# A change to a kernel

A Trainium2 kernel in Tile for eight cores. Each change is traced through the code before it is run; then its result is given, and at the end why.

## The inputs

From the reference program:

~~~python
kernel_name = 'mk_vit_tower_cls_d1_tok_img1024_r4_0a2d14'
~~~

The reference program's inputs, by name, type and shape, before any split over the cores:

~~~text
x: bfloat16 [64, 3, 96, 96]
cls_tok: bfloat16 [1, 1, 256]
L0_tok_W: bfloat16 [256, 768]
L0_tok_b: bfloat16 [256]
L0_attn_W_key: bfloat16 [256, 256]
L0_attn_W_query: bfloat16 [256, 256]
L0_attn_W_value: bfloat16 [256, 256]
L0_attn_W_proj: bfloat16 [256, 256]
L0_ffn_weight: bfloat16 [256, 256]
L0_ffn_bias: bfloat16 [256]
~~~

## The kernel

This version passes the check below.

~~~python
import contextlib
import ml_dtypes
import numpy as np
from concourse import bass_isa
import concourse.tile as tile
from concourse import mybir
from concourse import replica_groups as rg
F32 = mybir.dt.float32
BF16 = mybir.dt.bfloat16
OP = mybir.AluOpType
ACT = mybir.ActivationFunctionType
AX = mybir.AxisListType
REDMAX = bass_isa.ReduceOp.max
GROUPS = [list(range(8))]
T = 37
NT = 8 * T
H = NT // 2
U = 99
def input_shard_spec():
    return {"x": (("core_a", "core_b", "hbm"), None, None, None)}
def _consts():
    import jax.numpy as jnp
    d = 128
    w = jnp.power(10000.0 * jnp.ones(d, dtype=jnp.float32), 2.0 * jnp.arange(d, dtype=jnp.float32) / d)
    pos = np.asarray(jnp.stack([jnp.sin(w), jnp.cos(w)], axis=1).reshape(-1), dtype=np.float32)
    pos = np.concatenate([pos - pos.mean(), pos.mean(keepdims=True)])
    hi = pos.astype(ml_dtypes.bfloat16)
    lo = (pos - hi.astype(np.float32)).astype(ml_dtypes.bfloat16)
    cls = (np.arange(NT) % T) == 0
    ind = np.stack([~cls / 256.0, cls / 256.0, ~cls * 1.0, ~cls * 1.0]).astype(ml_dtypes.bfloat16)
    return np.stack([hi, lo]), ind
def _peer(arm):
    me = arm.logical
    root = rg.logical_to_physical_core_id(me - me % 8, arm.node_id_4)
    peer = rg.CoreAddress.from_physical(root)
    mask = rg.get_dma_mask_from_physical(arm.pa.phys, root)
    return peer.pnc, peer.rid, mask
def kernel(tc: tile.TileContext, ins: dict, outs: list) -> None:
    nc = tc.nc
    cpos, cind = _consts()
    cdram = (nc.inline_tensor(cpos, name="kpos"), nc.inline_tensor(cind, name="kind"))
    with tc.sbuf_pool(name="sb", bufs=1) as sb, tc.psum_pool(name="ps", bufs=1) as pool:
        n = [0]
        def ps(shape, dt, name, bank):
            n[0] += 1
            return pool.tile(shape, dt, name=f"{name}_{n[0]}", tag=f"{name}_{n[0]}", offset=2048 * bank)
        every = sb.tile([128, 32], F32, name="every")
        G = sb.tile([U, 7, 3, 256], BF16, name="G")
        every2 = sb.tile([128, 24], F32, name="every2")
        G2 = sb.tile([U, 8, 768], BF16, name="G2")
        with tc.manual_schedule(), contextlib.ExitStack() as stack:
            def collective():
                return stack.enter_context(tc.collective(replica_groups=GROUPS, shared_outs=[every[:], G[:], every2[:], G2[:]], sems=6))
            _main(tc, nc, ins, outs[0], cdram, sb, ps, every, G, every2, G2, collective)
def _main(tc, nc, ins, out, cdram, sb, ps, every, G, every2, G2, collective):
    v, s, g, pe, sy = nc.vector, nc.scalar, nc.gpsimd, nc.tensor, nc.sync
    x = ins["x"]
    W = sb.tile([128, 2, 768], BF16, name="W")
    xs = sb.tile([96, 3, 768], BF16, name="xs")
    def load_x(eng, c):
        eng.dma_start(out=xs[:, c, :], in_=x[:, c, :, :].rearrange("n h w -> n (h w)").rearrange("n (k f) -> n k f", f=768))
    def wtile(name):
        return sb.tile([128, 2, 256], BF16, name="t_" + name)
    wn = {}
    def load_w(eng, name):
        t = sb.tile([128, 2, 256], BF16, name="n_" + name)
        eng.dma_start(out=t[:], in_=ins[name][:, :].rearrange("(h p) c -> p h c", p=128))
        wn[name] = t
    s.preload_act_table_set("natural_log_exp_and_others")
    sy.dma_start(out=W[:], in_=ins["L0_tok_W"][:, :].rearrange("(h p) d -> p h d", p=128))
    load_x(s, 0)
    load_x(sy, 1)
    load_x(s, 2)
    wkT, wqT, wvT = wtile("wk"), wtile("wq"), wtile("wv")
    def load_t(eng, t, name):
        eng.dma_start_transpose(out=t[:], in_=ins[name][:, :])
    load_w(sy, "L0_ffn_weight")
    load_t(sy, wkT, "L0_attn_W_key")
    load_w(sy, "L0_attn_W_proj")
    load_t(sy, wqT, "L0_attn_W_query")
    load_t(sy, wvT, "L0_attn_W_value")
    ind = sb.tile([4, NT], BF16, name="ind")
    crow = sb.tile([4, 257], BF16, name="crow")
    s.dma_start(out=crow[2:4], in_=cdram[0][:, :])
    s.dma_start(out=ind[:], in_=cdram[1][:, :])
    warm = sb.tile([128, 512], BF16, name="warm")
    v.memset(warm[:], 0.0)
    identf = sb.tile([128, 128], F32, name="identf")
    v.memset(identf[:], 0.0)
    rb = sb.tile([2, 256], BF16, name="rb")
    mb = sb.tile([2, 256], BF16, name="mb")
    v.memset(mb[:], 1.0)
    g.dma_start(out=rb[0:1], in_=ins["L0_tok_b"][:].rearrange("(o c) -> o c", o=1))
    g.dma_start(out=rb[1:2], in_=ins["cls_tok"][0, :, :])
    g.affine_select(out=identf[:], in_=identf[:], pattern=[[1, 128]], compare_op=OP.not_equal, fill=1.0, base=0, channel_multiplier=-1)
    g.dma_start(out=mb[1:2], in_=ins["L0_ffn_bias"][:].rearrange("(o c) -> o c", o=1))
    pwarm = ps([128, 512], F32, "pwarm", 7)
    for _ in range(7):
        pe.matmul(pwarm[:], warm[:, 0:128], warm[:], start=True, stop=True)
    cmat = sb.tile([128, 2, 256], BF16, name="cmat")
    v.memset(cmat[:], -1.0 / 256.0)
    ones = sb.tile([128, 128], BF16, name="ones")
    v.memset(ones[:], 1.0 / 256.0)
    ident = sb.tile([128, 128], BF16, name="ident")
    v.tensor_copy(out=ident[:], in_=identf[:])
    for kt in range(2):
        v.tensor_scalar(out=cmat[:, kt, kt * 128 : kt * 128 + 128], in0=identf[:], scalar1=-1.0 / 256.0, scalar2=None, op0=OP.add)
    par = sb.tile([128, 2], F32, name="par")
    for r in range(2):
        v.tensor_reduce(out=par[:, r : r + 1], in_=identf[:].rearrange("p (h r d) -> p r h d", r=2, d=16)[:, r], axis=AX.XY, op=OP.add)
    epsc = sb.tile([128, 1], F32, name="epsc")
    sel = sb.tile([128, 2, 64], BF16, name="sel")
    mrow = sb.tile([128, 8, T], BF16, name="mrow")
    onesblk = sb.tile([128, 32], BF16, name="onesblk")
    vblk = sb.tile([128, 8, 8, 32], BF16, name="vblk")
    dT = sb.tile([128, 2, 300], BF16, name="dT")
    sq = sb.tile([128, 2, NT], BF16, name="sq")
    xn = [sb.tile([128, 2, H + 27], BF16, name=f"xn{i}") for i in range(2)]
    km = [sb.tile([128, 2, 4, 2, 64], BF16, name=f"km{i}") for i in range(2)]
    qT = [sb.tile([128, 2, H], BF16, name=f"qT{i}") for i in range(2)]
    OT = sb.tile([128, 300, 2], BF16, name="OT")
    mean = sb.tile([2, 300], BF16, name="mean")
    xq = sb.tile([128, 3, 2, 100], BF16, name="xq")
    am = sb.tile([128, 4], F32, name="am")
    span = sb.tile([128, 6], F32, name="span")
    wa0 = sb.tile([128, 1], F32, name="wa0")
    wa = sb.tile([128, 4], F32, name="wa")
    g.memset(epsc[:], 1e-5)
    g.memset(mrow[:], 0.0)
    g.affine_select(out=mrow[:], in_=mrow[:], pattern=[[0, 8], [1, T]], compare_op=OP.is_ge, fill=-1e30, base=0, channel_multiplier=-1)
    def pool_rest():
        for r in range(2):
            g.tensor_copy(out=sel[:, r, :], in_=identf[:, 0:64])
        for i in range(2):
            g.memset(xn[i][:, :, H:], 0.0)
            g.memset(km[i][:].rearrange("p h n r k -> p (h n r) k")[:, :, T:64], 0.0)
        g.memset(dT[:, :, NT:], 0.0)
        g.memset(OT[:, NT:], 0.0)
        g.memset(mean[:], 1.0)
        g.memset(am[:], 1.0)
        g.memset(span[:], 0.0)
        g.memset(onesblk[:], 0.0)
        g.memset(onesblk[0:64, 0:16], 2.0**-8)
        g.memset(onesblk[64:128, 16:32], 2.0**-8)
        g.partition_all_reduce(wa[:, 0:1], wa0[:], channels=128, reduce_op=REDMAX)
        g.memset(vblk[:], 0.0)
    xr = sb.tile([96, 3, 6, 128], BF16, name="xr")
    xT = sb.tile([128, 3, 6, 96], BF16, name="xT")
    wT = sb.tile([128, 6, 256], BF16, name="wT")
    Wv = W[:].rearrange("p h (a k c) -> p h c a k", a=2, c=3)
    def copy(eng, dst, src):
        eng.copy(out=dst, in_=src) if eng is s else eng.tensor_copy(out=dst, in_=src)
    def reorder(c):
        v.tensor_copy(
            out=xr[:, c].rearrange("p w (h q) -> p w h q", h=8),
            in_=xs[:, c, :].rearrange("p (h w q) -> p w h q", h=8, w=6),
        )
    def xprep(c, eng):
        px = ps([128, 6, 96], BF16, "px", 4 + c)
        for w in range(6):
            pe.transpose(out=px[:, w, :], in_=xr[:, c, w], identity=ident[0:96, 0:96])
        copy(eng, xT[:, c], px[:])
    wpm = sb.tile([128, 8], BF16, name="wpm")
    nm = sb.tile([128, 6], F32, name="nm")
    def wmeans():
        p = ps([128, 6], F32, "pcw", 0)
        for q in range(6):
            for kt in range(2):
                pe.matmul(p[:, q : q + 1], Wv[:, kt, q // 2, q % 2, :], ones[:, 0:1], start=(kt == 0), stop=(kt == 1))
        return p
    pws = {}
    def wprep(c):
        pw = ps([128, 2, 256], BF16, "pw", 1 + c)
        for a in range(2):
            for kt in range(2):
                pe.transpose(out=pw[:, a, kt * 128 : kt * 128 + 128], in_=Wv[:, kt, c, a, :], identity=ident[:])
        pws[c] = pw
    def wcopy(q, eng):
        if eng is s:
            s.activation(out=wT[:, q, :], in_=pws[q // 2][:, q % 2], func=ACT.Identity, bias=nm[:, q : q + 1])
        else:
            v.tensor_scalar(out=wT[:, q, :], in0=pws[q // 2][:, q % 2], scalar1=nm[:, q : q + 1], scalar2=None, op0=OP.add)
    def tpose(t, name, bank):
        p = ps([128, 2, 256], BF16, "p_" + name, bank)
        for kt in range(2):
            for hf in range(2):
                pe.transpose(out=p[:, kt, hf * 128 : hf * 128 + 128], in_=t[:, hf, kt * 128 : kt * 128 + 128], identity=ident[:])
        return p
    wpc = wtile("wpc")
    wn_f = wn["L0_ffn_weight"]
    msum = sb.tile([2, 1], F32, name="msum")
    def patch(c, dst, lhs, nh):
        for a in range(2):
            q = 2 * c + a
            rhs = xT[:, c].rearrange("p w (nh a) -> p a nh w", a=2)[:, a, nh]
            for d, l in zip(dst, lhs(q)):
                pe.matmul(d, l, rhs, start=False, stop=(q == 5), skip_group_check=True)
    def inner(p):
        return p.rearrange("p (n t) -> p n t", t=T)[:, :, 1:T]
    pcw = wmeans()
    reorder(0)
    wprep(0)
    v.tensor_scalar(out=nm[:], in0=pcw[:], scalar1=-1.0, scalar2=None, op0=OP.mult)
    v.tensor_copy(out=wpm[:, 2:8], in_=pcw[:])
    wcopy(0, s)
    wcopy(1, s)
    reorder(1)
    reorder(2)
    v.tensor_reduce(out=msum[:], in_=rb[:], axis=AX.X, op=OP.add)
    xprep(0, v)
    v.tensor_scalar(out=crow[0:2, 0:256], in0=rb[:], scalar1=256.0, scalar2=msum[:], op0=OP.mult, op1=OP.subtract)
    v.tensor_copy(out=crow[0:2, 256:257], in_=msum[:])
    wprep(1)
    wcopy(2, s)
    wcopy(3, s)
    xprep(1, v)
    wprep(2)
    wcopy(4, s)
    wcopy(5, s)
    xprep(2, v)
    v.tensor_reduce(out=wa0[:], in_=wn_f[:], axis=AX.XY, op=OP.max, apply_absolute_value=True)
    pool_rest()
    cc = collective()
    wp = wn["L0_attn_W_proj"]
    cut = (slice(0, H), slice(H, NT))
    rs = sb.tile([128, NT], F32, name="rs")
    pd = [ps([128, 2, 256], F32, "pd", i) for i in range(2)]
    def patch_d(c, i):
        dst = [inner(pd[i][:, hf, 0:H]) for hf in range(2)]
        patch(c, dst, lambda q: [wT[:, q, hf * 128 : hf * 128 + 128] for hf in range(2)], slice(24 * i, 24 * i + 24))
    def rows(dst, lhs, c, first):
        pe.matmul(dst, lhs, ind[:, c], start=first, stop=False, skip_group_check=True)
    def rows_d(i):
        for hf in range(2):
            rows(pd[i][:, hf, 0:H], crow[:, hf * 128 : hf * 128 + 128], cut[i], hf == 0)
    pvar = {}
    def square1(i):
        if i == 0:
            s.activation(out=sq[:, :, cut[i]], in_=pd[i][:, :, 0:H], func=ACT.Square)
        else:
            v.tensor_tensor(out=sq[:, :, cut[i]], in0=dT[:, :, cut[i]], in1=dT[:, :, cut[i]], op=OP.mult)
    def variance(i, bank):
        pvar[i] = ps([128, 512], F32, "pvar", bank)
        for kt in range(2):
            pe.matmul(pvar[i][:, 0:H], ones[:], sq[:, kt, cut[i]], start=(kt == 0), stop=(kt == 1))
    def rstd(i):
        s.activation(out=rs[:, cut[i]], in_=pvar[i][:, 0:H], func=ACT.Ln, bias=epsc[:])
        s.activation(out=rs[:, cut[i]], in_=rs[:, cut[i]], func=ACT.Exp, scale=-0.5)
    def rowsave(i, eng):
        copy(eng, dT[:, :, cut[i]], pd[i][:, :, 0:H])
    def normal(i):
        c = cut[i]
        v.tensor_tensor(out=xn[i][:, :, 0:H], in0=dT[:, :, c], in1=rs[:, c].rearrange("p (o c) -> p o c", o=1).to_broadcast([128, 2, H]), op=OP.mult)
    def qk(w, i, name, bank):
        p = ps([128, 2, H], F32, name, bank)
        for hf in range(2):
            for kt in range(2):
                pe.matmul(p[:, hf, :], w[:, kt, hf * 128 : hf * 128 + 128], xn[i][:, kt, 0:H], start=(kt == 0), stop=(kt == 1))
        return p
    def kevac(p, i, r, eng):
        src = p[:].rearrange("p h (n t) -> p h n t", t=T)
        dst = km[i][:, :, :, r, 0:T]
        m = par[:, r : r + 1]
        if eng is s:
            s.activation(out=dst, in_=src, func=ACT.Copy, scale=m)
        else:
            v.tensor_scalar(out=dst, in0=src, scalar1=m, scalar2=None, op0=OP.mult)
    def qevac(p, i):
        v.tensor_copy(out=qT[i][:], in_=p[:])
    pv = {}
    def vmat(i, b0, b1):
        for r, b in enumerate((b0, b1)):
            pv[i, r] = ps([128, 4, 128], F32, "pv", b)
        for n in range(4):
            for kt in range(2):
                for r in range(2):
                    pe.matmul(pv[i, r][64 * r : 64 * r + 64, n, :], xn[i][:, kt, n * T : n * T + 64], wvT[:, kt].rearrange("p (h r d) -> p r h d", r=2, d=16)[:, r], start=(kt == 0), stop=(kt == 1))
    def vevac(i, r, eng):
        rows = slice(64 * r, 64 * r + 64)
        dst = vblk[rows, 4 * i : 4 * i + 4, :, 16 * r : 16 * r + 16].rearrange("p n h d -> p (n h) d")
        copy(eng, dst, pv[i, r][rows].rearrange("p n (h d) -> p (n h) d", d=16))
    E = [[sb.tile([128, 4, 2, 2, T], BF16, name=f"E{i}{b}") for b in range(2)] for i in range(2)]
    rec = sb.tile([128, 2, 4, 2, T], F32, name="rec")
    pS, pD, pO = {}, {}, {}
    def masks(i, b, bank):
        pS[i, b] = ps([128, 2, 512], F32, "pS", bank)
        for j in range(2):
            pe.matmul(pS[i, b][:, j, 0:NT], sel[:].rearrange("p a k -> p (a k)"), mrow[:].rearrange("p a q -> p (a q)"), start=True, stop=False, skip_group_check=True)
    def scores(i, b):
        for n in range(4):
            for hf in range(2):
                for j in range(2):
                    r = slice(32 * (2 * b + j), 32 * (2 * b + j) + 32)
                    pe.matmul(
                        pS[i, b][:, j, (n * 2 + hf) * T : (n * 2 + hf) * T + T],
                        km[i][r, hf, n].rearrange("p r k -> p (r k)"), qT[i][r, hf, n * T : n * T + T],
                        start=False, stop=True, skip_group_check=True,
                    )
    def exps(i, b):
        s.activation(
            out=E[i][b][:].rearrange("p n j h q -> p j n (h q)"),
            in_=pS[i, b][:, :, 0:NT].rearrange("p j (n c) -> p j n c", n=4), func=ACT.Exp, scale=1.0 / 1024.0,
        )
    def denominators(i):
        for j in range(4):
            pe.matmul(pD[i][32 * j : 32 * j + 32, 0:NT], onesblk[:], E[i][j // 2][:, :, j % 2].rearrange("p n h q -> p n (h q)"), start=True, stop=True)
    def values(i):
        for n in range(4):
            for hf in range(2):
                for j in range(4):
                    pe.matmul(
                        pO[i][32 * j : 32 * j + 32, (n * 2 + hf) * T : (n * 2 + hf) * T + T],
                        vblk[:, 4 * i + n, 4 * hf + j, :], E[i][j // 2][:, n, j % 2, hf, :], start=True, stop=True,
                    )
    def rlog(i):
        s.activation(out=rec[:, i].rearrange("p n h q -> p (n h q)"), in_=pD[i][:, 0:NT], func=ACT.Ln)
    def rexp(i):
        r = rec[:, i].rearrange("p n h q -> p (n h q)")
        s.activation(out=r, in_=r, func=ACT.Exp, scale=-1.0, accum_out=span[:, 3 + i : 4 + i])
    def normalise(i):
        v.tensor_tensor(
            out=OT[:, i * H : i * H + H, :].rearrange("p (n q) h -> p n h q", q=T),
            in0=pO[i][:, 0:NT].rearrange("p (n h q) -> p n h q", n=4, h=2), in1=rec[:, i], op=OP.mult,
        )
    R4, GRID = 1.0 + 2.0**-20, 1.5 * 2**14
    wq8 = sb.tile([128, 2, 256], BF16, name="wq8")
    wn8 = sb.tile([128, 2, 256], BF16, name="wn8")
    wb = sb.tile([128, 2, 256], F32, name="wb")
    wr = sb.tile([128, 2, 256], F32, name="wr")
    tok = [slice(u * U, u * U + U) for u in range(3)]
    pd2 = [None] * 3
    def carry(u, bank):
        pd2[u] = ps([U, 512], F32, "pd2", bank)
        for kt in range(2):
            pe.matmul(pd2[u][:, 0:256], dT[:, kt, tok[u]], cmat[:, kt, :], start=(kt == 0), stop=False)
    def project(u):
        for kt in range(2):
            pe.matmul(pd2[u][:, 0:256], OT[:, tok[u], kt], wpc[:, kt, :], start=False, stop=(kt == 1))
    def fill(k, bank):
        p = ps([128, 512], F32, "pidle", bank)
        for _ in range(k):
            pe.matmul(p[:], warm[:, 0:128], warm[:], start=True, stop=True)
    rows_d(0)
    patch_d(0, 0)
    patch_d(1, 0)
    rows_d(1)
    patch_d(0, 1)
    patch_d(2, 0)
    patch_d(1, 1)
    square1(0)
    rowsave(0, s)
    patch_d(2, 1)
    variance(0, 5)
    rowsave(1, v)
    square1(1)
    masks(0, 0, 6)
    pc = ps([128, 2, 256], F32, "pc", 1)
    for kt in range(2):
        for hf in range(2):
            pe.matmul(pc[:, kt, :], wp[:, hf, kt * 128 : kt * 128 + 128], cmat[:, hf, :], start=(hf == 0), stop=(hf == 1))
    variance(1, 4)
    pfb = ps([128, 4], F32, "pfb", 3)
    for kt in range(2):
        for hf in range(2):
            pe.matmul(pfb[:, kt : kt + 1], wp[:, hf, kt * 128 : kt * 128 + 128], ones[:, 0:1], start=(hf == 0), stop=(hf == 1))
    for i in range(2):
        rstd(i)
    normal(0)
    def centred(kt):
        v.tensor_scalar(out=wpc[:, kt], in0=pc[:, kt], scalar1=2.0**-16, scalar2=None, op0=OP.mult)
    v.tensor_scalar(out=wpm[:, 0:2], in0=pfb[:, 0:2], scalar1=2.0**-16, scalar2=None, op0=OP.mult)
    v.tensor_scalar(out=wpc[:], in0=pc[:], scalar1=2.0**-16, scalar2=None, op0=OP.mult)
    normal(1)
    pkA = qk(wkT, 0, "pk", 2)
    pqA = qk(wqT, 0, "pq", 3)
    masks(0, 1, 4)
    kevac(pkA, 0, 0, s)
    kevac(pkA, 0, 1, s)
    qevac(pqA, 0)
    v.tensor_scalar(out=wa[:, 0:1], in0=wa[:, 0:1], scalar1=1.0, scalar2=None, op0=OP.max)
    pkB = [ps([128, H], F32, "pk", b) for b in range(2)]
    for hf in range(2):
        for kt in range(2):
            pe.matmul(pkB[hf][:], wkT[:, kt, hf * 128 : hf * 128 + 128], xn[1][:, kt, 0:H], start=(kt == 0), stop=(kt == 1))
    pqB = qk(wqT, 1, "pq", 3)
    scores(0, 0)
    scores(0, 1)
    for hf, eng in enumerate((s, v)):
        for r in range(2):
            p, dst = pkB[hf][:].rearrange("p (n t) -> p n t", t=T), km[1][:, hf, :, r, 0:T]
            if eng is s:
                s.activation(out=dst, in_=p, func=ACT.Copy, scale=par[:, r : r + 1])
            else:
                v.tensor_scalar(out=dst, in0=p, scalar1=par[:, r : r + 1], scalar2=None, op0=OP.mult)
    exps(0, 0)
    v.reciprocal(out=wa[:, 1:2], in_=wa[:, 0:1])
    qevac(pqB, 1)
    exps(0, 1)
    masks(1, 0, 0)
    scores(1, 0)
    exps(1, 0)
    masks(1, 1, 6)
    scores(1, 1)
    exps(1, 1)
    v.tensor_scalar(out=wb[:], in0=wn_f[:], scalar1=wa[:, 1:2], scalar2=448.0 * 2**20, op0=OP.mult, op1=OP.mult)
    v.tensor_scalar(out=wa[:, 3:4], in0=wa[:, 0:1], scalar1=448.0**-2, scalar2=None, op0=OP.mult)
    v.scalar_tensor_tensor(out=wr[:], in0=wb[:], scalar=R4, in1=wb[:], op0=OP.mult, op1=OP.subtract)
    vmat(0, 2, 3)
    vevac(0, 0, v)
    vevac(0, 1, s)
    pD[0] = ps([128, 512], F32, "pD", 0)
    denominators(0)
    vmat(1, 4, 5)
    vevac(1, 0, v)
    vevac(1, 1, v)
    pD[1] = ps([128, 512], F32, "pD", 1)
    denominators(1)
    rlog(0)
    rlog(1)
    rexp(0)
    rexp(1)
    pO[0] = ps([128, 512], F32, "pO", 6)
    values(0)
    carry(0, 2)
    carry(1, 3)
    carry(2, 0)
    pO[1] = ps([128, 512], F32, "pO", 7)
    values(1)
    normalise(0)
    normalise(1)
    project(0)
    project(1)
    project(2)
    def square(u):
        s.activation(out=junk[:], in_=pd2[u][:, 0:256], func=ACT.Square, accum_out=span[0:U, u : u + 1])
    def peak(u):
        v.tensor_reduce(out=am[0:U, u : u + 1], in_=pd2[u][:, 0:256], axis=AX.X, op=OP.max, apply_absolute_value=True)
    junk = sb.tile([U, 256], BF16, name="junk")
    for u in range(3):
        square(u)
        peak(u)
        if u == 0:
            v.tensor_scalar(out=wn8[:], in0=wr[:], scalar1=GRID, scalar2=GRID, op0=OP.add, op1=OP.subtract)
    v.tensor_reduce(out=span[:, 5:6], in_=span[:, 0:5], axis=AX.X, op=OP.add)
    v.tensor_scalar(out=am[:, 3:4], in0=span[:, 5:6], scalar1=1e26, scalar2=0.5, op0=OP.is_lt, op1=OP.is_lt)
    r2 = sb.tile([U, 3], F32, name="r2")
    s.activation(out=r2[:], in_=span[0:U, 0:3], func=ACT.Ln, scale=1.0 / 256.0, bias=epsc[0:U])
    s.activation(out=r2[:], in_=r2[:], func=ACT.Exp, scale=-0.5)
    v.tensor_tensor(out=am[0:U, 0:3], in0=am[0:U, 0:3], in1=r2[:], op=OP.mult)
    mine = sb.tile([128, 4], F32, name="mine")
    g.partition_all_reduce(mine[:], am[:], channels=128, reduce_op=REDMAX)
    inc = cc.remote_dma_broadcast_einops(every[:], mine[:], remote_sem=cc.sems[0], repeat="R p f -> S p (R f)")
    cc.wait_inc(cc.sems[0], inc, acquire=[every[:]])
    xh = sb.tile([U, 3, 256], BF16, name="xh")
    pxh = [ps([128, 2, 512], BF16, "pxh", b) for b in (1, 4)]
    pm = ps([1, 512], F32, "pm", 5)
    def means(pm):
        rows(pm[:, 0:NT], crow[:, 256:257], slice(0, NT), True)
        for c in range(3):
            patch(c, [inner(pm[:, 0:NT])], lambda q: [wpm[:, 2 + q : 3 + q]], slice(0, 48))
        for kt in range(2):
            pe.matmul(pm[:, 0:NT], wpm[:, kt : kt + 1], OT[:, 0:NT, kt], start=False, stop=(kt == 1), skip_group_check=True)
    def restore(u):
        pe.matmul(pd2[u][:, 0:256], mean[:, tok[u]], mb[:], start=False, stop=True, skip_group_check=True)
    def hat(u):
        s.activation(out=xh[:, u], in_=pd2[u][:, 0:256], func=ACT.Copy, scale=r2[:, u : u + 1])
    def flip(u):
        for hf in range(2):
            pe.transpose(out=pxh[u > 0][:, hf, max(u - 1, 0) * 100 : max(u - 1, 0) * 100 + U], in_=xh[:, u, hf * 128 : hf * 128 + 128], identity=ident[0:U, 0:U])
    pwf = tpose(wn8, "wf", 6)
    means(pm)
    copy(v, wq8[:], pwf[:])
    for u in range(3):
        hat(u)
        flip(u)
    copy(s, mean[0:1, 0:NT], pm[:, 0:NT])
    for u in range(3):
        restore(u)
    fill(3, 7)
    xa = sb.tile([128, 4], F32, name="xa")
    qb = sb.tile([128, 3, 2, 100], F32, name="qb")
    qr = sb.tile([128, 3, 2, 100], F32, name="qr")
    deq = sb.tile([128, 1], F32, name="deq")
    wqs = sb.tile([128, 2, 256], BF16, name="wqs")
    ob = sb.tile([U, 3, 256], BF16, name="ob")
    def scales(src):
        v.tensor_reduce(out=xa[:, 0:1], in_=src, axis=AX.XY, op=OP.max)
        v.reciprocal(out=xa[:, 1:2], in_=xa[:, 0:1])
        v.tensor_tensor(out=deq[:], in0=xa[:, 0:1], in1=wa[:, 3:4], op=OP.mult)
    def blow(u, eng):
        src = pxh[u > 0][:, :, max(u - 1, 0) * 100 : max(u - 1, 0) * 100 + U]
        if eng is s:
            s.activation(out=qb[:, u, :, 0:U], in_=src, func=ACT.Copy, scale=xa[:, 2:3])
        else:
            v.tensor_scalar(out=qb[:, u, :, 0:U], in0=src, scalar1=xa[:, 1:2], scalar2=448.0 * 2**20, op0=OP.mult, op1=OP.mult)
    def grid(u):
        v.scalar_tensor_tensor(out=qr[:, u, :, 0:U], in0=qb[:, u, :, 0:U], scalar=R4, in1=qb[:, u, :, 0:U], op0=OP.mult, op1=OP.subtract)
        v.tensor_scalar(out=xq[:, u, :, 0:U], in0=qr[:, u, :, 0:U], scalar1=GRID, scalar2=GRID, op0=OP.add, op1=OP.subtract)
    def ffn(u):
        for kt in range(2):
            pe.matmul(pd2[u][:, 0:256], xq[:, u, kt, 0:U], wqs[:, kt, :], start=False, stop=(kt == 1), skip_group_check=True)
    def weigh():
        s.activation(out=wqs[:], in_=wq8[:], func=ACT.Copy, scale=deq[:])
    redo = sb.tile([128, 1], mybir.dt.int32, name="redo")
    every4 = every[:].rearrange("p (r f) -> p r f", f=4)
    scales(every4[:, :, 0:3])
    blow(0, v)
    v.tensor_scalar(out=xa[:, 2:3], in0=xa[:, 1:2], scalar1=448.0 * 2**20, scalar2=None, op0=OP.mult)
    weigh()
    blow(1, s)
    blow(2, s)
    for u in range(3):
        grid(u)
        ffn(u)
    v.tensor_reduce(out=redo[:], in_=every4[:, :, 3], axis=AX.X, op=OP.max)
    copy(s, ob[:, 0], pd2[0][:, 0:256])
    copy(v, ob[:, 1], pd2[1][:, 0:256])
    copy(s, ob[:, 2], pd2[2][:, 0:256])
    of = out[:, :, :].rearrange("n t c -> (n t) c")
    og = of.rearrange("(r t) c -> r t c", t=NT)
    for arm in tc.SwitchCoreId(engines=[mybir.EngineType.Pool, mybir.EngineType.SP]):
        r = arm.logical % 8
        if r == 0:
            total = 0
            for k in range(1, 8):
                kp = rg.logical_to_physical_core_id(arm.logical + k, arm.node_id_4)
                total += bin(rg.get_dma_mask_from_physical(kp, arm.pa.phys)).count("1")
            def own(u):
                m = U if u < 2 else U - 1
                sy.dma_start(out=of[u * U : u * U + m, :], in_=ob[0:m, u])
            def others(u):
                m = U if u < 2 else U - 1
                cc.wait_inc(cc.sems[1 + u], total, acquire=[G[:, :, u, :]])
                sy.dma_start(out=og[1:8, u * U : u * U + m, :].rearrange("r p c -> p r c"), in_=G[0:m, :, u, :])
            own(0)
            own(1)
            others(0)
            own(2)
            others(1)
            others(2)
        else:
            pnc, rid, mask = _peer(arm)
            for u in range(3):
                cc.remote_dma(G[:, r - 1, u], ob[:, u], remote_sem=cc.sems[1 + u], pid=pnc, routing_id=rid, dma_engine_mask=mask)
    flag = nc.values_load(redo[0:1, 0:1], skip_runtime_bounds_check_because="the flag is a maximum of zeros and ones")
    with tc.If(flag > 0):
        for n in range(8):
            i, m = n // 4, n % 4
            pz = ps([T, 4, 512], F32, "pz", 0)
            for hf in range(2):
                for j in range(4):
                    c = slice(128 * hf, 128 * hf + 128)
                    r = slice(32 * j, 32 * j + 32)
                    pe.matmul(pz[:, j, c], mrow[:, 0, :], sel[:].rearrange("p a k -> p (a k)"), start=True, stop=False, skip_group_check=True)
                    pe.matmul(pz[:, j, c], qT[i][r, hf, m * T : m * T + T], km[i][r, hf, m].rearrange("p r k -> p (r k)"), start=False, stop=True, skip_group_check=True)
            pz16 = pz[:, :, 0:256].rearrange("p j (g k) -> p j g k", k=64)
            mx = sb.tile([T, 4, 4], F32, name=f"mx{n}")
            sh = sb.tile([T, 4, 4, 64], F32, name=f"sh{n % 2}_{n}", tag=f"sh{n % 2}")
            eq = sb.tile([T, 8, 128], BF16, name=f"eq{n % 2}_{n}", tag=f"eq{n % 2}")
            v.tensor_reduce(out=mx[:], in_=pz16, axis=AX.X, op=OP.max)
            v.tensor_tensor(out=sh[:], in0=pz16, in1=mx[:].rearrange("p j (g o) -> p j g o", o=1).to_broadcast([T, 4, 4, 64]), op=OP.subtract)
            s.activation(out=eq[:].rearrange("p g k -> p (g k)"), in_=sh[:].rearrange("p j g k -> p (j g k)"), func=ACT.Exp, scale=1.0 / 1024.0)
            pt = ps([128, 8, T + 1], BF16, "pt", 4)
            for k in range(8):
                pe.transpose(out=pt[:, k, 0:T], in_=eq[:, k], identity=ident[0:T, 0:T])
            for b in range(2):
                v.tensor_copy(out=E[i][b][:, m], in_=pt[:].rearrange("p (b j h) q -> p b j h q", h=2, b=2)[:, b, :, :, 0:T])
        for i in range(2):
            pD[i] = ps([128, 512], F32, "pD", 3)
            denominators(i)
            rlog(i)
            rexp(i)
            pO[i] = ps([128, 512], F32, "pO", 4)
            values(i)
            normalise(i)
        for u in range(3):
            pd2[u] = ps([U, 512], F32, "pd2", 5 + u)
            for kt in range(2):
                pe.matmul(pd2[u][:, 0:256], dT[:, kt, tok[u]], cmat[:, kt, :], start=(kt == 0), stop=False)
            project(u)
            square(u)
            peak(u)
        s.activation(out=r2[:], in_=span[0:U, 0:3], func=ACT.Ln, scale=1.0 / 256.0, bias=epsc[0:U])
        s.activation(out=r2[:], in_=r2[:], func=ACT.Exp, scale=-0.5)
        v.tensor_tensor(out=am[0:U, 0:3], in0=am[0:U, 0:3], in1=r2[:], op=OP.mult)
        mine2 = sb.tile([128, 3], F32, name="mine2")
        g.partition_all_reduce(mine2[:], am[:, 0:3], channels=128, reduce_op=REDMAX)
        inc = cc.remote_dma_broadcast_einops(every2[:], mine2[:], remote_sem=cc.sems[4], repeat="R p f -> S p (R f)")
        cc.wait_inc(cc.sems[4], inc, acquire=[every2[:]])
        pm = ps([1, 512], F32, "pm", 4)
        means(pm)
        copy(v, mean[0:1, 0:NT], pm[:, 0:NT])
        pxh[:] = [ps([128, 2, 512], BF16, "pxh", b) for b in (0, 1)]
        for u in range(3):
            hat(u)
            flip(u)
            restore(u)
        scales(every2[:].rearrange("p (r f) -> p r f", f=3))
        weigh()
        for u in range(3):
            blow(u, v)
            grid(u)
            ffn(u)
            copy(v, ob[:, u], pd2[u][:, 0:256])
        inc = cc.remote_dma_broadcast_einops(G2[:], ob[:].rearrange("p u c -> p (u c)"), remote_sem=cc.sems[5], repeat="R p f -> S p R f")
        cc.wait_inc(cc.sems[5], inc, acquire=[G2[:]])
        for u in range(3):
            m = U if u < 2 else U - 1
            sy.dma_start(out=og[:, u * U : u * U + m, :].rearrange("r p c -> p r c"), in_=G2[0:m, :, u * 256 : u * 256 + 256])
~~~

## The check

Each version is built for the chip and then run in the instruction-level simulator with its race detector on. The run must end, and the outputs must be finite and agree with the reference within bounds. A version can fail by a data race, a semaphore race, a deadlock, NaN or inf, wrong values, a read of memory that it has not written, or a refusal by the build. The simulator fills memory that was never written with NaN and refuses most reads of bytes that still belong to an earlier tile. Tile gives a tile its slot at its first write; tiles of one tag take their slots in the order in which the code first writes them, while other ready work may be reordered; a deadlock over slots is found when the kernel is built.

## Change 1, to the kernel above

~~~diff
--- before.py
+++ after.py
@@ -317,10 +317,10 @@
     def rexp(i):
         r = rec[:, i].rearrange("p n h q -> p (n h q)")
         s.activation(out=r, in_=r, func=ACT.Exp, scale=-1.0, accum_out=span[:, 3 + i : 4 + i])
-    def normalise(i):
+    def normalise(i, n0, n1):
         v.tensor_tensor(
-            out=OT[:, i * H : i * H + H, :].rearrange("p (n q) h -> p n h q", q=T),
-            in0=pO[i][:, 0:NT].rearrange("p (n h q) -> p n h q", n=4, h=2), in1=rec[:, i], op=OP.mult,
+            out=OT[:, i * H + n0 * T : i * H + n1 * T, :].rearrange("p (n q) h -> p n h q", q=T),
+            in0=pO[i][:, 0:NT].rearrange("p (n h q) -> p n h q", n=4, h=2)[:, n0:n1], in1=rec[:, i, n0:n1], op=OP.mult,
         )
     R4, GRID = 1.0 + 2.0**-20, 1.5 * 2**14
     wq8 = sb.tile([128, 2, 256], BF16, name="wq8")
@@ -340,6 +340,16 @@
         p = ps([128, 512], F32, "pidle", bank)
         for _ in range(k):
             pe.matmul(p[:], warm[:, 0:128], warm[:], start=True, stop=True)
+    pms = []
+    def means_x(bank):
+        pm = ps([1, 512], F32, "pm", bank)
+        pms.append(pm)
+        rows(pm[:, 0:NT], crow[:, 256:257], slice(0, NT), True)
+        for c in range(3):
+            patch(c, [inner(pm[:, 0:NT])], lambda q: [wpm[:, 2 + q : 3 + q]], slice(0, 48))
+    def means_o():
+        for kt in range(2):
+            pe.matmul(pms[0][:, 0:NT], wpm[:, kt : kt + 1], OT[:, 0:NT, kt], start=False, stop=(kt == 1), skip_group_check=True)
     rows_d(0)
     patch_d(0, 0)
     patch_d(1, 0)
@@ -396,6 +406,7 @@
     v.reciprocal(out=wa[:, 1:2], in_=wa[:, 0:1])
     qevac(pqB, 1)
     exps(0, 1)
+    vmat(0, 2, 3)
     masks(1, 0, 0)
     scores(1, 0)
     exps(1, 0)
@@ -404,30 +415,31 @@
     exps(1, 1)
     v.tensor_scalar(out=wb[:], in0=wn_f[:], scalar1=wa[:, 1:2], scalar2=448.0 * 2**20, op0=OP.mult, op1=OP.mult)
     v.tensor_scalar(out=wa[:, 3:4], in0=wa[:, 0:1], scalar1=448.0**-2, scalar2=None, op0=OP.mult)
+    vevac(0, 0, v)
+    vevac(0, 1, v)
     v.scalar_tensor_tensor(out=wr[:], in0=wb[:], scalar=R4, in1=wb[:], op0=OP.mult, op1=OP.subtract)
-    vmat(0, 2, 3)
-    vevac(0, 0, v)
-    vevac(0, 1, s)
+    vmat(1, 4, 5)
+    carry(0, 2)
     pD[0] = ps([128, 512], F32, "pD", 0)
     denominators(0)
-    vmat(1, 4, 5)
-    vevac(1, 0, v)
-    vevac(1, 1, v)
     pD[1] = ps([128, 512], F32, "pD", 1)
     denominators(1)
     rlog(0)
+    rexp(0)
     rlog(1)
-    rexp(0)
     rexp(1)
+    vevac(1, 0, v)
+    vevac(1, 1, v)
     pO[0] = ps([128, 512], F32, "pO", 6)
     values(0)
-    carry(0, 2)
     carry(1, 3)
-    carry(2, 0)
+    carry(2, 4)
     pO[1] = ps([128, 512], F32, "pO", 7)
     values(1)
-    normalise(0)
-    normalise(1)
+    means_x(5)
+    normalise(0, 0, 4)
+    normalise(1, 0, 2)
+    normalise(1, 2, 4)
     project(0)
     project(1)
     project(2)
@@ -452,14 +464,7 @@
     inc = cc.remote_dma_broadcast_einops(every[:], mine[:], remote_sem=cc.sems[0], repeat="R p f -> S p (R f)")
     cc.wait_inc(cc.sems[0], inc, acquire=[every[:]])
     xh = sb.tile([U, 3, 256], BF16, name="xh")
-    pxh = [ps([128, 2, 512], BF16, "pxh", b) for b in (1, 4)]
-    pm = ps([1, 512], F32, "pm", 5)
-    def means(pm):
-        rows(pm[:, 0:NT], crow[:, 256:257], slice(0, NT), True)
-        for c in range(3):
-            patch(c, [inner(pm[:, 0:NT])], lambda q: [wpm[:, 2 + q : 3 + q]], slice(0, 48))
-        for kt in range(2):
-            pe.matmul(pm[:, 0:NT], wpm[:, kt : kt + 1], OT[:, 0:NT, kt], start=False, stop=(kt == 1), skip_group_check=True)
+    pxh = [ps([128, 2, 512], BF16, "pxh", b) for b in (0, 1)]
     def restore(u):
         pe.matmul(pd2[u][:, 0:256], mean[:, tok[u]], mb[:], start=False, stop=True, skip_group_check=True)
     def hat(u):
@@ -468,12 +473,12 @@
         for hf in range(2):
             pe.transpose(out=pxh[u > 0][:, hf, max(u - 1, 0) * 100 : max(u - 1, 0) * 100 + U], in_=xh[:, u, hf * 128 : hf * 128 + 128], identity=ident[0:U, 0:U])
     pwf = tpose(wn8, "wf", 6)
-    means(pm)
+    means_o()
     copy(v, wq8[:], pwf[:])
     for u in range(3):
         hat(u)
         flip(u)
-    copy(s, mean[0:1, 0:NT], pm[:, 0:NT])
+    copy(s, mean[0:1, 0:NT], pms[0][:, 0:NT])
     for u in range(3):
         restore(u)
     fill(3, 7)
@@ -572,7 +577,7 @@
             rexp(i)
             pO[i] = ps([128, 512], F32, "pO", 4)
             values(i)
-            normalise(i)
+            normalise(i, 0, 4)
         for u in range(3):
             pd2[u] = ps([U, 512], F32, "pd2", 5 + u)
             for kt in range(2):
@@ -587,9 +592,9 @@
         g.partition_all_reduce(mine2[:], am[:, 0:3], channels=128, reduce_op=REDMAX)
         inc = cc.remote_dma_broadcast_einops(every2[:], mine2[:], remote_sem=cc.sems[4], repeat="R p f -> S p (R f)")
         cc.wait_inc(cc.sems[4], inc, acquire=[every2[:]])
-        pm = ps([1, 512], F32, "pm", 4)
-        means(pm)
-        copy(v, mean[0:1, 0:NT], pm[:, 0:NT])
+        means_x(4)
+        means_o()
+        copy(v, mean[0:1, 0:NT], pms[-1][:, 0:NT])
         pxh[:] = [ps([128, 2, 512], BF16, "pxh", b) for b in (0, 1)]
         for u in range(3):
             hat(u)
~~~

### Trace

1. Hunks, in order.
- `normalise(i, n0, n1)`: slices OT, pO[i] and rec[:, i] by image.
- New `pms = []`, `means_x(bank)` and `means_o()`: the old `means` cut in two. The first allocates a [1, 512] F32 tile (one bank) and appends it; the second accumulates into `pms[0]`.
- `vmat(0, 2, 3)` moves ahead of `masks(1, 0, 0)`.
- vevac(0, *) both go on v, before wr. vmat(1, 4, 5), then carry(0, 2), come before pD[0]. rexp(0) precedes rlog(1). vevac(1, *) follow the reciprocals' issue. carry(2) takes bank 4 instead of 0. means_x(5) is added before the normalise calls, and normalise(1) is split.
- pxh goes to banks 0 and 1; the old `pm` and `means` are removed.
- `means_o()` replaces `means(pm)`; the copy reads `pms[0]`.
- Redo block: `normalise(i, 0, 4)`.
- Redo block: `means_x(4)`, `means_o()`, and a copy from `pms[-1]`.

2. normalise shapes. For i=1, n0=2, n1=4, with H=148 and T=37, the OT rows are 148+74=222 to 148+148=296, which is 74 rows and n=2 under `(n q)`. in0 is [128, 2, 2, 37] after `[:, n0:n1]`, and rec[:, 1, 2:4] is [128, 2, 2, 37]. The n0=0, n1=2 call covers rows 148 to 222. Together they cover rows 148..295 once. There is one PSUM input (pO) and one SBUF input (rec), so the rule of at most one PSUM tensor input on VectorE is met. Closed.

3. Does the earlier vmat(0, 2, 3) take banks still in use? Bank 2 last held pkA, read by `kevac(pkA, 0, 0, s)` and `kevac(pkA, 0, 1, s)`. Bank 3 held pqA, then pqB, and `qevac(pqB, 1)` stands before the new vmat. masks(1, 0, 0) takes banks 0 and 1 (4096 bytes), which pkB held; its evacuations precede. masks(1, 1, 6) takes 6 and 7 after exps(0, 0). No overlap with 2 or 3. xn[0] columns n*37 to n*37+64 reach 175, and the pool memset fills H: to 175. Closed.

4. PE order after exps(1, 1): vmat(1, 4, 5) needs banks 4 and 5, held by pS[0, 1], whose reader `exps(0, 1)` is issued earlier. carry(0, 2) needs pv[0, 0] drained, and `vevac(0, 0, v)` is earlier on v, where only wb and the wa multiply stand in front. wb needs the reciprocal, which needs the pool reduction; none of these waits on a later PE instruction. pD[0] takes bank 0 after exps(1, 0); pD[1] takes bank 1, also pS[1, 0]. No cycle.

5. vevac(1, *) now stand after rexp(1) in the code, but v does not wait for ScalarE there; its input is pv[1, *], and it writes vblk. `values(1)` follows them, so vblk rows for images 4..7 are written first. values(0) uses images 0..3, written by vevac(0, *). pO[0] in bank 6 needs exps(1, 1), pO[1] in bank 7 likewise. carry(1, 3) needs vevac(0, 1); carry(2, 4) needs vevac(1, 0). means_x(5) needs vevac(1, 1). All of these are issued before their users. The engine order is free of a cycle.

6. Do the open accumulation groups disturb one another? Open together are pd2 in banks 2, 3, 4 and pms[0] in bank 5. The Trainium skill's PSUM page says a `first_mm` matmul clears the bits of the whole 2 KiB bank containing its output, on the quadrants written, and no other bank. Each group has its bank alone. The rows matmul of means_x has start=True on bank 5; patch and means_o follow with start=False there. pxh transposes in banks 0 and 1 clear bits only there. pD[0] and pD[1] were read by rlog before. wf in bank 6 follows normalise(0), fill in bank 7 follows normalise(1). On the main path the sum in pms[0] is rows + 6 patch products + 2 OT products, as before. means_x reads wpm columns 2..7, xT, crow and ind, all written in preparation.

7. On the main path `pms[0]` is then read by `copy(s, mean[0:1, 0:NT], pms[0][:, 0:NT])`. No tile takes bank 5 between means_x(5) and this copy. Question: does any later line still name pms[0]?

8. The redo block under `with tc.If(flag > 0):` is traced with its emitted order. For n in 0..7, pz takes banks 0..3 and pt bank 4. Then pD[i] takes bank 3, pO[i] bank 4. In the u loop, `pd2[u] = ps([U, 512], F32, "pd2", 5 + u)`: u=0 takes bank 5, u=1 bank 6, u=2 bank 7. So bank 5, that of pms[0], passes to a new pd2[0], whose first write is the matmul with `dT[:, kt, tok[u]]`.

9. Further down, `means_x(4)` appends a second tile, so `pms` has two entries: pms[0] in bank 5 and pms[1] in bank 4. Next comes `means_o()`, whose body is `pe.matmul(pms[0][:, 0:NT], ...)`. The index is the literal 0, so it names the main-path tile in bank 5, while the copy after it reads `pms[-1]`, that is pms[1]. The two halves therefore go to different tiles in this block.

10. Consequence for slots. Tile gives a tile its slot at its first write, and the release of a tile depends on all of its accessors. pms[0] now has two accessors inside the redo block (kt=0 and kt=1 of means_o). The new pd2[0] overlaps bank 5, so its first matmul must await the release of pms[0]. That release comes after means_o, which stands later on the same PE queue. means_o itself comes after `cc.wait_inc(cc.sems[4], ...)`, whose data derive from mine2, from am, from `peak(0)`, which reads the new pd2[0]. So pd2[0] waits for pms[0], and pms[0]'s last access waits for pd2[0].

11. Does the untaken branch hide this? If the flag is 0 at run time, none of these matmuls runs. But the block is still traced, and slots and releases are settled at the build, where a deadlock over slots is found. Whether the drawn input raises the flag does not decide it. How `manual_schedule` treats an explicit `offset=` is not printed; two overlapping live tiles are nevertheless what the lines describe. In the earlier form each redo pass wrote its own fresh `pm` and never named the old one.

12. If the build let it through and the branch ran, pms[0] writes would land on partition 0 of pd2[0] columns 0..295 and add to it, and `mean` would lack its OT share: wrong values on a chip. If the branch did not run, the main path of steps 2 to 7 would give the same results.

13. Remaining: `pxh[:] = [... for b in (0, 1)]` in redo follows pz, whose readers are done. `copy(v, mean..., pms[-1])` reads columns written by means_x. No other fault.

14. Weighing: the main path looks sound. The one fault is `pms[0]` in `means_o`, used again after bank 5 has passed to the redo pd2[0]; it closes a cycle of slot waits that the build should meet on every schedule. Wrong values come second and need the branch to run; a pass needs the build to overlook the late accessor. The forecast is a deadlock found at build.

Verdict before the run: it deadlocks (chance of passing: 9 in 100).

### Result

The version deadlocked.

~~~text
concourse.bass_interp.DeadlockException: Deadlock detected!
Tile pd2_60_2965 (needed by I-2966, InstMatmult from kernel.py::584) is waiting for a slot of tag 'pd2_60' (without tag= or offset=, a tile's tag is its name) of pool 'ps' (bufs=1); live tiles on the bytes of that tag's free slots: pm_35_588.
If tiles on the same bytes must be live at the same time, give one of them other bytes, for example with offset= or a larger ring window.
Core 0, ins I-2967, InstMatmult from kernel.py::584 deadlocked waiting for instruction I-2966, InstMatmult from kernel.py::584 to start in instruction I-2967
Core 0, ins I-2968, InstMatmult from kernel.py::338 deadlocked waiting for instruction I-2967, InstMatmult from kernel.py::584 to start in instruction I-2968
Core 0, ins I-2969, InstMatmult from kernel.py::338 deadlocked waiting for instruction I-2968, InstMatmult from kernel.py::338 to start in instruction I-2969
Core 0, ins I-2970, InstActivation from kernel.py::447 deadlocked waiting for instruction I-2969, InstMatmult from kernel.py::338 to complete in instruction I-2970
Core 0, ins I-2971, InstTensorReduce from kernel.py::449 deadlocked waiting for instruction I-2970, InstActivation from kernel.py::447 to complete in instruction I-2971
Core 0, ins I-2973, InstMatmult from kernel.py::584 deadlocked waiting for instruction I-2969, InstMatmult from kernel.py::338 to start in instruction I-2973
Core 0, ins I-2974, InstMatmult from kernel.py::584 deadlocked waiting for instruction I-2973, InstMatmult from kernel.py::584 to start in instruction I-2974
Core 0, ins I-2975, InstMatmult from kernel.py::338 deadlocked waiting for instruction I-2974, InstMatmult from kernel.py::584 to start in instruction I-2975
Core 0, ins I-2976, InstMatmult from kernel.py::338 deadlocked waiting for instruction I-2975, InstMatmult from kernel.py::338 to start in instruction I-2976
Core 0, ins I-2977, InstActivation from kernel.py::447 deadlocked waiting for instruction I-2976, InstMatmult f
~~~

## Trying a fix

Step 10 found this fault. The message's tile pd2_60_2965, needed by I-2966 at line 584, is the redo block's pd2[0] on bank 5, and the live tile pm_35_588 is pms[0], kept alive by the literal index in `means_o`. The repair must make the redo call name its own tile.

~~~diff
--- before.py
+++ after.py
@@ -350,5 +350,5 @@
     def means_o():
         for kt in range(2):
-            pe.matmul(pms[0][:, 0:NT], wpm[:, kt : kt + 1], OT[:, 0:NT, kt], start=False, stop=(kt == 1), skip_group_check=True)
+            pe.matmul(pms[-1][:, 0:NT], wpm[:, kt : kt + 1], OT[:, 0:NT, kt], start=False, stop=(kt == 1), skip_group_check=True)
     rows_d(0)
     patch_d(0, 0)
~~~

On the main path `pms` has one entry, so `pms[-1]` is still the tile in bank 5. In the redo block it is the tile that `means_x(4)` has just appended in bank 4, so the old tile's last reader is the main-path copy and bank 5 is free for pd2[0]. The remaining risk is a second fault in the moved main-path lines that the build stop hid; banks 0 to 7 show no overlap there. Chance of passing: 88 in 100.

The patched version passed the check.

The run confirms that `pms[-1]` in `means_o` frees bank 5 for the redo `pd2[0]`, and it shows no second fault behind the stop; the patched version was not run on a chip. The patch cures the fault for the check and gives up no part of the change. Whether the redo branch ran is not printed, so the pass alone does not prove that branch's values.

## Why change 1 failed

The rule is that a slot is free only after all accessors of its old tile. It comes from Tile's release, which depends on every accessor, and the message bears it out for tiles placed by offset. Before change 1, `means(pm)` took its tile as an argument, so the redo block could name only the `pm` that it had just made, and nothing there touched the main-path tile.

On a chip. The build stops while the instructions are being ordered, so no program exists and nothing reaches a chip.

The trace in hindsight. Steps 9 and 10 decided it, and they hold on the stale index and the slot it keeps.

Step 10 closes the circle partly by a false link: "`means_o` itself comes after `cc.wait_inc(cc.sems[4], ...)`". That call executes nothing and holds no engine; it binds later accesses of `every2`, and `means_o` reads `wpm` and `OT`. PE order, also named there, suffices.

Step 12 (not run): "columns 0..295 and add to it". The add holds for columns 0..255. Columns 256..295 have clear bits after the start=True matmul of `pd2[0]`, so the first matmul of `means_o` would overwrite them.

The result settles step 11's doubt about `offset=`: overlapping bytes are tracked. Step 12's wrong-tile fault is absent from the patched version, where both `means_o` and the redo copy name the bank 4 tile.

To carry over. When a function that took its PSUM tile as an argument is split and the halves share a list, check for each call which tile a literal index names. A stale name keeps the old tile live at least up to that access (to the end of the `tc.If` where the tile was written before it and is used inside it, as here), so a tile on its bank that is first written earlier in the code must wait for it; where the stale access must itself come after that tile's write, as in PE order here, neither can start.
